# Re-timed attention and feed-forward schedule in the FFN module, with changed PSUM and SBUF buffer counts

A Trainium2 kernel in Tile, reviewed for correctness before it was run.

## The reference

~~~python
import numpy as np
import jax
import jax.numpy as jnp
def _softmax(x, axis=-1):
    return jax.nn.softmax(x, axis=axis)
def _gelu(x):
    return jax.nn.gelu(x, approximate=True)
def _silu(x):
    return jax.nn.silu(x)
def _sigmoid(x):
    return jax.nn.sigmoid(x)
def _layernorm(x, axis=-1, eps=1e-05):
    m = jnp.mean(x, axis=axis, keepdims=True)
    v = jnp.var(x, axis=axis, keepdims=True)
    return (x - m) / jnp.sqrt(v + eps)
def _scatter_add(tgt, idx, src, axis=0):
    return tgt.at[idx].add(src)
def _segment_sum(src, seg, n):
    return jax.ops.segment_sum(src, seg, n)
kernel_name = 'mk_macaron_d1_jaxref_r8_7cb82f'
def setup_inputs(seed: int=0):
    np.random.seed(seed)
    _w = jnp.asarray
    def _L0_attn_setup():
        import jax, jax.numpy as jnp
        import numpy as np
        DIM = 128
        HEADS = 16
        HIDDEN = 512
        EPS_ATTN = 1e-06
        EPS_LN = 1e-05
        def layer_norm(x, g, b):
            mu = jnp.mean(x, axis=-1, keepdims=True)
            var = jnp.var(x, axis=-1, keepdims=True)
            return (x - mu) * jax.lax.rsqrt(var + EPS_LN) * g + b
        key = jax.random.key(seed)
        ks = jax.random.split(key, 8)
        s = 0.02
        return {'x': jax.random.normal(ks[0], (4, 512, DIM), jnp.float32), 'norm1_g': jnp.ones((DIM,), jnp.float32), 'norm1_b': jnp.zeros((DIM,), jnp.float32), 'qkv_w': jax.random.normal(ks[1], (3 * DIM, DIM), jnp.float32) * s, 'proj_w': jax.random.normal(ks[2], (DIM, DIM), jnp.float32) * s, 'proj_b': jnp.zeros((DIM,), jnp.float32), 'norm2_g': jnp.ones((DIM,), jnp.float32), 'norm2_b': jnp.zeros((DIM,), jnp.float32), 'fc1_w': jax.random.normal(ks[3], (HIDDEN, DIM), jnp.float32) * s, 'fc1_b': jnp.zeros((HIDDEN,), jnp.float32), 'fc2_w': jax.random.normal(ks[4], (DIM, HIDDEN), jnp.float32) * s, 'fc2_b': jnp.zeros((DIM,), jnp.float32)}
    _L0_attn_in = _L0_attn_setup()
    def _L0_ffn_setup():
        import jax, jax.numpy as jnp
        import numpy as np
        DIM = 128
        DEPTH = 6
        HEADS = 16
        DIM_HEAD = 64
        WINDOW = 32
        INNER = HEADS * DIM_HEAD
        DIM_INNER = int(DIM * 4 * 2 / 3)
        QK_SCALE = 8.0
        def shift_tokens(t):
            a, s = jnp.split(t, 2, -1)
            s = jnp.pad(s, ((0, 0), (1, 0), (0, 0)))[:, :-1]
            return jnp.concatenate([a, s], -1)
        def l2norm(t):
            return t / jnp.maximum(jnp.linalg.norm(t, axis=-1, keepdims=True), 1e-12)
        def rotate_half(x):
            x1, x2 = jnp.split(x, 2, -1)
            return jnp.concatenate([-x2, x1], -1)
        def rotary_tables(n):
            half = jnp.arange(0, DIM_HEAD, 2, dtype=jnp.float32)
            inv_freq = 1.0 / 10000.0 ** (half / DIM_HEAD)
            t = jnp.arange(n, dtype=jnp.float32)
            freqs = t[:, None] * inv_freq[None, :]
            freqs = jnp.concatenate([freqs, freqs], -1)
            base_scale = (half + 0.4 * DIM_HEAD) / (1.4 * DIM_HEAD)
            power = (t - n // 2) / (WINDOW // 2)
            scale = base_scale[None, :] ** power[:, None]
            scale = jnp.concatenate([scale, scale], -1)
            return (freqs, scale)
        def local_attention(q, k, v):
            b, h, n, d = q.shape
            w = WINDOW
            nw = n // w
            bq = q.reshape(b, h, nw, w, d)
            bk = k.reshape(b, h, nw, w, d)
            bv = v.reshape(b, h, nw, w, d)
            def look(t):
                p = jnp.pad(t, ((0, 0), (0, 0), (1, 0), (0, 0), (0, 0)))
                return jnp.concatenate([p[:, :, :nw], p[:, :, 1:]], axis=3)
            bk2, bv2 = (look(bk), look(bv))
            seq = jnp.arange(n).reshape(nw, w)
            seq_p = jnp.pad(seq, ((1, 0), (0, 0)), constant_values=-1)
            jt = jnp.concatenate([seq_p[:nw], seq_p[1:]], axis=1)
            it = seq[:, :, None]
            jb = jt[:, None, :]
            mask = (it < jb) | (it > jb + w) | (jb == -1)
            sim = jnp.einsum('bhwie,bhwje->bhwij', bq, bk2) * QK_SCALE
            sim = jnp.where(mask, -jnp.finfo(sim.dtype).max, sim)
            attn = jax.nn.softmax(sim, -1)
            out = jnp.einsum('bhwij,bhwje->bhwie', attn, bv2)
            return out.reshape(b, h, n, d)
        def attn_layer(x, Wqkv, qs, ksc, Wo):
            b, n, _ = x.shape
            qkv = x @ Wqkv
            q, k, v = jnp.split(qkv, 3, -1)
            sh = lambda t: t.reshape(b, n, HEADS, DIM_HEAD).transpose(0, 2, 1, 3)
            q, k, v = (sh(q), sh(k), sh(v))
            q = l2norm(q) * qs
            k = l2norm(k) * ksc
            freqs, scale = rotary_tables(n)
            cos, sin = (jnp.cos(freqs), jnp.sin(freqs))
            q = q * cos * scale + rotate_half(q) * sin * scale
            inv = 1.0 / scale
            k = k * cos * inv + rotate_half(k) * sin * inv
            out = local_attention(q, k, v)
            out = out.transpose(0, 2, 1, 3).reshape(b, n, INNER)
            return out @ Wo
        def ffn_layer(x, g, bln, W1, b1, W2, b2):
            mu = x.mean(-1, keepdims=True)
            var = ((x - mu) ** 2).mean(-1, keepdims=True)
            xn = (x - mu) / jnp.sqrt(var + 1e-05) * g + bln
            hg = xn @ W1 + b1
            a, gate = jnp.split(hg, 2, -1)
            return a * jax.nn.gelu(gate, approximate=False) @ W2 + b2
        key = jax.random.key(seed)
        ks = jax.random.split(key, 8)
        B, N = (2, 256)
        init = lambda k, shape: jax.random.normal(k, shape, jnp.float32) * 0.02
        return {'x': jax.random.normal(ks[0], (B, N, DIM), jnp.float32), 'Wqkv': init(ks[1], (DEPTH, DIM, 3 * INNER)), 'q_scale': jnp.ones((DEPTH, DIM_HEAD), jnp.float32), 'k_scale': jnp.ones((DEPTH, DIM_HEAD), jnp.float32), 'Wo': init(ks[2], (DEPTH, INNER, DIM)), 'ln_g': jnp.ones((DEPTH, DIM), jnp.float32), 'ln_b': jnp.zeros((DEPTH, DIM), jnp.float32), 'W1': init(ks[3], (DEPTH, DIM, 2 * DIM_INNER)), 'b1': jnp.zeros((DEPTH, 2 * DIM_INNER), jnp.float32), 'W2': init(ks[4], (DEPTH, DIM_INNER, DIM)), 'b2': jnp.zeros((DEPTH, DIM), jnp.float32)}
    _L0_ffn_in = _L0_ffn_setup()
    _d = {'L0_attn_x': _L0_attn_in['x'], 'L0_attn_norm1_g': _L0_attn_in['norm1_g'], 'L0_attn_norm1_b': _L0_attn_in['norm1_b'], 'L0_attn_qkv_w': _L0_attn_in['qkv_w'], 'L0_attn_proj_w': _L0_attn_in['proj_w'], 'L0_attn_proj_b': _L0_attn_in['proj_b'], 'L0_attn_norm2_g': _L0_attn_in['norm2_g'], 'L0_attn_norm2_b': _L0_attn_in['norm2_b'], 'L0_attn_fc1_w': _L0_attn_in['fc1_w'], 'L0_attn_fc1_b': _L0_attn_in['fc1_b'], 'L0_attn_fc2_w': _L0_attn_in['fc2_w'], 'L0_attn_fc2_b': _L0_attn_in['fc2_b'], 'L0_ffn_Wqkv': _L0_ffn_in['Wqkv'], 'L0_ffn_q_scale': _L0_ffn_in['q_scale'], 'L0_ffn_k_scale': _L0_ffn_in['k_scale'], 'L0_ffn_Wo': _L0_ffn_in['Wo'], 'L0_ffn_ln_g': _L0_ffn_in['ln_g'], 'L0_ffn_ln_b': _L0_ffn_in['ln_b'], 'L0_ffn_W1': _L0_ffn_in['W1'], 'L0_ffn_b1': _L0_ffn_in['b1'], 'L0_ffn_W2': _L0_ffn_in['W2'], 'L0_ffn_b2': _L0_ffn_in['b2']}
    _x0 = _d['L0_attn_x']
    _d['L0_attn_x'] = jax.random.normal(jax.random.fold_in(jax.random.key(seed), 1), (1, 2048, 128), dtype=_x0.dtype)
    del _x0
    return _d
def reference(L0_attn_x, L0_attn_norm1_g, L0_attn_norm1_b, L0_attn_qkv_w, L0_attn_proj_w, L0_attn_proj_b, L0_attn_norm2_g, L0_attn_norm2_b, L0_attn_fc1_w, L0_attn_fc1_b, L0_attn_fc2_w, L0_attn_fc2_b, L0_ffn_Wqkv, L0_ffn_q_scale, L0_ffn_k_scale, L0_ffn_Wo, L0_ffn_ln_g, L0_ffn_ln_b, L0_ffn_W1, L0_ffn_b1, L0_ffn_W2, L0_ffn_b2):
    def _L0_attn_ref(x, norm1_g, norm1_b, qkv_w, proj_w, proj_b, norm2_g, norm2_b, fc1_w, fc1_b, fc2_w, fc2_b):
        import jax, jax.numpy as jnp
        import numpy as np
        DIM = 128
        HEADS = 16
        HIDDEN = 512
        EPS_ATTN = 1e-06
        EPS_LN = 1e-05
        def layer_norm(x, g, b):
            mu = jnp.mean(x, axis=-1, keepdims=True)
            var = jnp.var(x, axis=-1, keepdims=True)
            return (x - mu) * jax.lax.rsqrt(var + EPS_LN) * g + b
        B, N, C = x.shape
        H = HEADS
        d = C // H
        h = layer_norm(x, norm1_g, norm1_b)
        qkv = jnp.einsum('bnc,oc->bno', h, qkv_w)
        qkv = qkv.reshape(B, N, 3, H, d)
        q = jnp.transpose(qkv[:, :, 0], (0, 2, 1, 3))
        k = jnp.transpose(qkv[:, :, 1], (0, 2, 1, 3))
        v = jnp.transpose(qkv[:, :, 2], (0, 2, 1, 3))
        q = jax.nn.elu(q) + 1.0
        k = jax.nn.elu(k) + 1.0
        kv = jnp.einsum('bhnd,bhne->bhde', k, v)
        ksum = jnp.sum(k, axis=2)
        z = 1.0 / (jnp.einsum('bhnd,bhd->bhn', q, ksum) + EPS_ATTN)
        attn_out = jnp.einsum('bhnd,bhde->bhne', q, kv) * z[..., None]
        attn_out = jnp.transpose(attn_out, (0, 2, 1, 3)).reshape(B, N, C)
        attn_out = jnp.einsum('bnc,oc->bno', attn_out, proj_w) + proj_b
        x = x + attn_out
        h = layer_norm(x, norm2_g, norm2_b)
        h = jax.nn.gelu(jnp.einsum('bnc,hc->bnh', h, fc1_w) + fc1_b, approximate=False)
        h = jnp.einsum('bnh,ch->bnc', h, fc2_w) + fc2_b
        return x + h
    def _L0_ffn_ref(x, Wqkv, q_scale, k_scale, Wo, ln_g, ln_b, W1, b1, W2, b2):
        import jax, jax.numpy as jnp
        import numpy as np
        DIM = 128
        DEPTH = 6
        HEADS = 16
        DIM_HEAD = 64
        WINDOW = 32
        INNER = HEADS * DIM_HEAD
        DIM_INNER = int(DIM * 4 * 2 / 3)
        QK_SCALE = 8.0
        def shift_tokens(t):
            a, s = jnp.split(t, 2, -1)
            s = jnp.pad(s, ((0, 0), (1, 0), (0, 0)))[:, :-1]
            return jnp.concatenate([a, s], -1)
        def l2norm(t):
            return t / jnp.maximum(jnp.linalg.norm(t, axis=-1, keepdims=True), 1e-12)
        def rotate_half(x):
            x1, x2 = jnp.split(x, 2, -1)
            return jnp.concatenate([-x2, x1], -1)
        def rotary_tables(n):
            half = jnp.arange(0, DIM_HEAD, 2, dtype=jnp.float32)
            inv_freq = 1.0 / 10000.0 ** (half / DIM_HEAD)
            t = jnp.arange(n, dtype=jnp.float32)
            freqs = t[:, None] * inv_freq[None, :]
            freqs = jnp.concatenate([freqs, freqs], -1)
            base_scale = (half + 0.4 * DIM_HEAD) / (1.4 * DIM_HEAD)
            power = (t - n // 2) / (WINDOW // 2)
            scale = base_scale[None, :] ** power[:, None]
            scale = jnp.concatenate([scale, scale], -1)
            return (freqs, scale)
        def local_attention(q, k, v):
            b, h, n, d = q.shape
            w = WINDOW
            nw = n // w
            bq = q.reshape(b, h, nw, w, d)
            bk = k.reshape(b, h, nw, w, d)
            bv = v.reshape(b, h, nw, w, d)
            def look(t):
                p = jnp.pad(t, ((0, 0), (0, 0), (1, 0), (0, 0), (0, 0)))
                return jnp.concatenate([p[:, :, :nw], p[:, :, 1:]], axis=3)
            bk2, bv2 = (look(bk), look(bv))
            seq = jnp.arange(n).reshape(nw, w)
            seq_p = jnp.pad(seq, ((1, 0), (0, 0)), constant_values=-1)
            jt = jnp.concatenate([seq_p[:nw], seq_p[1:]], axis=1)
            it = seq[:, :, None]
            jb = jt[:, None, :]
            mask = (it < jb) | (it > jb + w) | (jb == -1)
            sim = jnp.einsum('bhwie,bhwje->bhwij', bq, bk2) * QK_SCALE
            sim = jnp.where(mask, -jnp.finfo(sim.dtype).max, sim)
            attn = jax.nn.softmax(sim, -1)
            out = jnp.einsum('bhwij,bhwje->bhwie', attn, bv2)
            return out.reshape(b, h, n, d)
        def attn_layer(x, Wqkv, qs, ksc, Wo):
            b, n, _ = x.shape
            qkv = x @ Wqkv
            q, k, v = jnp.split(qkv, 3, -1)
            sh = lambda t: t.reshape(b, n, HEADS, DIM_HEAD).transpose(0, 2, 1, 3)
            q, k, v = (sh(q), sh(k), sh(v))
            q = l2norm(q) * qs
            k = l2norm(k) * ksc
            freqs, scale = rotary_tables(n)
            cos, sin = (jnp.cos(freqs), jnp.sin(freqs))
            q = q * cos * scale + rotate_half(q) * sin * scale
            inv = 1.0 / scale
            k = k * cos * inv + rotate_half(k) * sin * inv
            out = local_attention(q, k, v)
            out = out.transpose(0, 2, 1, 3).reshape(b, n, INNER)
            return out @ Wo
        def ffn_layer(x, g, bln, W1, b1, W2, b2):
            mu = x.mean(-1, keepdims=True)
            var = ((x - mu) ** 2).mean(-1, keepdims=True)
            xn = (x - mu) / jnp.sqrt(var + 1e-05) * g + bln
            hg = xn @ W1 + b1
            a, gate = jnp.split(hg, 2, -1)
            return a * jax.nn.gelu(gate, approximate=False) @ W2 + b2
        for i in range(DEPTH):
            x = attn_layer(shift_tokens(x), Wqkv[i], q_scale[i], k_scale[i], Wo[i]) + x
            x = ffn_layer(shift_tokens(x), ln_g[i], ln_b[i], W1[i], b1[i], W2[i], b2[i]) + x
        return x
    x = L0_attn_x
    x = x + 0.5 * _L0_ffn_ref(_layernorm(x, axis=-1), L0_ffn_Wqkv, L0_ffn_q_scale, L0_ffn_k_scale, L0_ffn_Wo, L0_ffn_ln_g, L0_ffn_ln_b, L0_ffn_W1, L0_ffn_b1, L0_ffn_W2, L0_ffn_b2)
    x = x + _L0_attn_ref(_layernorm(x, axis=-1), L0_attn_norm1_g, L0_attn_norm1_b, L0_attn_qkv_w, L0_attn_proj_w, L0_attn_proj_b, L0_attn_norm2_g, L0_attn_norm2_b, L0_attn_fc1_w, L0_attn_fc1_b, L0_attn_fc2_w, L0_attn_fc2_b)
    x = x + 0.5 * _L0_ffn_ref(_layernorm(x, axis=-1), L0_ffn_Wqkv, L0_ffn_q_scale, L0_ffn_k_scale, L0_ffn_Wo, L0_ffn_ln_g, L0_ffn_ln_b, L0_ffn_W1, L0_ffn_b1, L0_ffn_W2, L0_ffn_b2)
    return x
_drawn_inputs = setup_inputs
def setup_inputs(seed=0):
    import zlib
    import numpy as np
    out = dict(_drawn_inputs(seed))
    spreads = {'L0_attn_norm1_g': (1.0, 0.6),
     'L0_attn_norm1_b': (0.0, 0.8),
     'L0_attn_proj_b': (0.0, 0.463),
     'L0_attn_norm2_g': (1.0, 0.6),
     'L0_attn_norm2_b': (0.0, 2.0),
     'L0_attn_fc1_b': (0.0, 0.8),
     'L0_attn_fc2_b': (0.0, 0.488),
     'L0_ffn_q_scale': (1.0, 0.6),
     'L0_ffn_k_scale': (1.0, 0.6),
     'L0_ffn_ln_g': (1.0, 0.6),
     'L0_ffn_ln_b': (0.0, 0.8),
     'L0_ffn_b1': (0.0, 0.8),
     'L0_ffn_b2': (0.0, 0.1)}
    factors = {'L0_attn_qkv_w': 8.0,
     'L0_attn_proj_w': 8.0,
     'L0_ffn_W1': 3.649,
     'L0_ffn_W2': 3.584,
     'L0_attn_fc1_w': 2.785}
    for name, (base, spread) in spreads.items():
        noise = np.random.default_rng([zlib.crc32(name.encode()), seed]).standard_normal(out[name].shape)
        drawn = base * np.exp(spread * noise) if base else spread * noise
        out[name] = jnp.asarray(drawn.astype(out[name].dtype))
    for name, factor in factors.items():
        out[name] = (out[name] * factor).astype(out[name].dtype)
    return out
~~~

## The kernel before

This version passed the check below.

~~~python
from contextlib import ExitStack
import concourse.bass as bass
import concourse.tile as tile
from concourse import mybir
from concourse._compat import with_exitstack
F32 = mybir.dt.float32
BF16 = mybir.dt.bfloat16
AF = mybir.ActivationFunctionType
ALU = mybir.AluOpType
AX = mybir.AxisListType
PSUM = bass.MemoryType.PSUM
P = 128
N = 2048
DEPTH = 6
HEADS = 16
DH = 64
INNER = HEADS * DH
WIN = 32
CH = 512
NCH = N // CH
AC = 256
NAC = N // AC
SQ = 64
SK = SQ + WIN
STEPS = 4
DI = 341
LASTI = DI - 2 * P
HID = 512
LN_EPS = 1e-5
@with_exitstack
def kernel_body(ctx: ExitStack, tc: tile.TileContext, a: dict, out: bass.AP):
    nc = tc.nc
    const = ctx.enter_context(tc.tile_pool(name="const", bufs=1))
    xo = const.tile([P, N], F32, name="xo")
    for c in range(NCH):
        nc.sync.dma_start(xo[:, c * CH : (c + 1) * CH], a["xT"][:, c * CH : (c + 1) * CH])
    rot = const.tile([P, 2, 3, AC], F32, name="rot")
    nc.sync.dma_start(rot.rearrange("p s r t -> p (s r t)"), a["rot"])
    qks = const.tile([P, DEPTH, 2, 2], F32, name="qks")
    nc.sync.dma_start(qks.rearrange("p l s h -> p (l s h)"), a["qks"])
    band = const.tile([P, 2, SK], BF16, name="band")
    nc.sync.dma_start(band, a["band"])
    ident_b = const.tile([P, P], BF16, name="ident_b")
    nc.sync.dma_start(ident_b, a["ident_b"])
    sq_consts = const.tile([P, 4, P], F32, name="sq_consts")
    nc.sync.dma_start(sq_consts, a["squares"])
    ident, hmask, sel_r, rot_m = (sq_consts[:, i, :] for i in range(4))
    sel = const.tile([P, 5, 32], F32, name="sel")
    nc.sync.dma_start(sel, a["sel"])
    lvec = const.tile([P, DEPTH, 9], F32, name="lvec")
    nc.sync.dma_start(lvec, a["lvec"])
    avec = const.tile([P, 10], F32, name="avec")
    nc.sync.dma_start(avec, a["avec"])
    mean_w = const.tile([P, P], F32, name="mean_w")
    nc.vector.memset(mean_w, 1.0 / P)
    eps_ln = const.tile([P, 1], F32, name="eps_ln")
    nc.vector.memset(eps_ln, LN_EPS)
    xa = const.tile([P, N + 1], F32, name="xa")
    xf = const.tile([P, N + 1], F32, name="xf")
    for t in (xa, xf):
        nc.gpsimd.memset(t[:, 0:1], 0.0)
    rnk = [const.tile([P, 2, P], F32, name=f"rnk{i}") for i in range(2)]
    for t in rnk:
        nc.gpsimd.memset(t, 0.0)
    def halves(t0, n):
        return ((slice(0, 64), slice(t0, t0 + n)), (slice(64, P), slice(t0 + 1, t0 + n + 1)))
    def mean_var(pool, ps, src, xc, nm):
        mean_ps = ps(f"mean_{nm}")
        nc.tensor.matmul(mean_ps, mean_w, src, start=True, stop=True)
        nc.vector.tensor_tensor(xc, src, mean_ps, ALU.subtract)
        sq = pool.tile([P, CH], F32, tag="lnsq", name=f"lnsq_{nm}", bufs=1)
        nc.scalar.activation(sq, xc, AF.Square)
        return sq
    def variances(sq, var):
        for j in range(4):
            nc.tensor.matmul(
                var[:, j : j + 1], sq[:, j * P : (j + 1) * P], mean_w[:, 0:1],
                start=True, stop=True,
            )
    def broadcast(ps, rstd, nm):
        rb = ps(f"rb_{nm}")
        for j in range(4):
            nc.tensor.matmul(
                rb[:, j * P : (j + 1) * P],
                rstd[:, j : j + 1].to_broadcast([P, P]),
                ident,
                start=True,
                stop=True,
            )
        return rb
    def layernorm(pool, ps, src, name, put):
        xc = pool.tile([P, N], F32, tag="xc", name=f"xc_{name}", bufs=1)
        var_ps = ps(f"var_{name}")
        for c in range(NCH):
            sq = mean_var(pool, ps, src(c), xc[:, c * CH : (c + 1) * CH], f"{name}_{c}")
            variances(sq, var_ps[:, 4 * c : 4 * c + 4])
        rstd = pool.tile([P, 4 * NCH], F32, tag="rstd", name=f"rstd_{name}", bufs=2)
        nc.scalar.activation(rstd, var_ps[:, 0 : 4 * NCH], AF.Sqrt, bias=eps_ln)
        nc.vector.reciprocal(rstd, rstd)
        for c in range(NCH):
            rb = broadcast(ps, rstd[:, 4 * c : 4 * c + 4], f"{name}_{c}")
            put(c, xc[:, c * CH : (c + 1) * CH], rb)
    def ffn_module(m, last):
        with ExitStack() as st:
            wp = st.enter_context(tc.tile_pool(name=f"w{m}", bufs=1))
            def load_qk(l, g):
                w = wp.tile([P, 4, P], F32, tag=f"wqk{g}", name=f"wqk{g}_{m}_{l}")
                nc.sync.dma_start(w, a["Wqk"][l].rearrange("p (g f) -> p g f", g=4)[:, g, :]
                                  .rearrange("p (u f) -> p u f", u=4))
                return w
            def load_v(l, j):
                w = wp.tile([P, CH], F32, tag=f"wv{j}", name=f"wv{j}_{m}_{l}")
                nc.sync.dma_start(w, a["Wv"][l, :, j * CH : (j + 1) * CH])
                return w
            def load_o(l):
                w = wp.tile([P, 8, P], F32, tag="wo", name=f"wo_{m}_{l}")
                nc.sync.dma_start(w, a["Wo"][l].rearrange("(c p) f -> p c f", p=P))
                return w
            def load_ffn(l):
                w1 = wp.tile([P, 2, DI], F32, tag="w1", name=f"w1_{m}_{l}")
                w2 = wp.tile([P, 3, P], F32, tag="w2", name=f"w2_{m}_{l}")
                nc.sync.dma_start(w1, a["W1"][l].rearrange("p (s f) -> p s f", s=2))
                nc.sync.dma_start(
                    w2[:, 0:2, :], a["W2"][l, 0 : 2 * P, :].rearrange("(c p) f -> p c f", p=P)
                )
                nc.sync.dma_start(w2[0:LASTI, 2, :], a["W2"][l, 2 * P : DI, :])
                return w1, w2
            wqk = [load_qk(0, g) for g in range(4)]
            wv = [load_v(0, j) for j in range(2)]
            wo = load_o(0)
            wf = load_ffn(0)
            with ExitStack() as ln:
                lp = ln.enter_context(tc.tile_pool(name=f"ln{m}", bufs=2))
                lps = ln.enter_context(tc.tile_pool(name=f"lps{m}", bufs=4, space=PSUM))
                def put(c, xc, rb):
                    for rows, cols in halves(c * CH, CH):
                        nc.vector.tensor_tensor(xa[rows, cols], xc[rows], rb[rows], ALU.mult)
                layernorm(
                    lp,
                    lambda nm: lps.tile([P, CH], F32, tag="s", name=nm),
                    lambda c: xo[:, c * CH : (c + 1) * CH],
                    f"o{m}",
                    put,
                )
            work = st.enter_context(tc.tile_pool(name=f"work{m}", bufs=2))
            ps_sim = st.enter_context(tc.tile_pool(name=f"ps_sim{m}", bufs=3, space=PSUM))
            ps_small = st.enter_context(tc.tile_pool(name=f"ps_small{m}", bufs=4, space=PSUM))
            ps_ss = st.enter_context(tc.tile_pool(name=f"ps_ss{m}", bufs=1, space=PSUM))
            def small(name):
                return ps_small.tile([P, CH], F32, tag="small", name=name)
            tabs = {}
            def tables(l, s):
                t = work.tile([P, 4, AC], F32, tag="tab", name=f"tab{s}_{m}_{l}", bufs=3)
                for i, (r, half) in enumerate(((0, 0), (1, 0), (2, 1), (0, 1))):
                    nc.gpsimd.tensor_scalar(
                        t[:, i, :], rot[:, s, r, :], qks[:, l, s, half : half + 1], None, ALU.mult
                    )
                tabs[l, s] = t
            chunks = {}
            def chunk(l, c):
                if (l, c) not in chunks:
                    chunks[l, c] = {"nm": f"{m}_{l}_{c}"}
                return chunks[l, c]
            def project(l, c, g, s):
                d = chunk(l, c)
                nm = f"{d['nm']}_{g}"
                if g == 0 and s == 0:
                    d["q"] = work.tile([P, 2, 4, AC], F32, tag="abq", name=f"abq_{nm}", bufs=1)
                if g % 2 == 0 and s == 1:
                    d["k", g // 2] = work.tile(
                        [P, 2, 2, AC], F32, tag="abk", name=f"abk_{nm}", bufs=3
                    )
                xs = xa[:, c * AC : (c + 1) * AC]
                ps = small(f"p{s}_{nm}")
                ps3 = ps.rearrange("p (u t) -> p u t", u=2)
                for u in range(2):
                    nc.tensor.matmul(
                        ps3[:, u, :], wqk[g][:, 2 * s + u, :], xs, start=True, stop=True
                    )
                prod = work.tile([P, 2, 2, AC], F32, tag="prod", name=f"prod{s}_{nm}", bufs=2)
                nc.vector.tensor_tensor(
                    prod,
                    ps3.unsqueeze(2).to_broadcast([P, 2, 2, AC]),
                    tabs[l, s].rearrange("p (u v) t -> p u v t", u=2),
                    ALU.mult,
                )
                sq = work.tile([P, 2, AC], F32, tag="sq", name=f"sq{s}_{nm}", bufs=4)
                nc.scalar.activation(sq, ps3, AF.Square)
                d["sq", g, s] = sq
                to = d["q"][:, :, g, :] if s == 0 else d["k", g // 2][:, :, g % 2, :]
                nc.gpsimd.tensor_tensor(to, prod[:, 0], prod[:, 1], ALU.add)
                if c == NAC - 1 and s == 1 and l + 1 < DEPTH:
                    wqk[g] = load_qk(l + 1, g)
            def square_sums(l, c, g):
                d = chunk(l, c)
                if g == 0:
                    d["ss"] = ps_ss.tile([P, CH], F32, tag="ss", name=f"ss_{d['nm']}")
                for u in range(4):
                    nc.tensor.matmul(
                        d["ss"][32 * u : 32 * u + 32, 0:AC],
                        sel[:, g, :],
                        d["sq", g, u // 2][:, u % 2, :],
                        start=(g == 0), stop=(g == 3),
                    )
            def values_proj(l, c, i):
                d = chunk(l, c)
                t, j = divmod(i, 2)
                ti = 2 * c + t
                nm = f"{d['nm']}_{i}"
                if j == 0:
                    d["v", t] = work.tile([P, INNER], F32, tag="v", name=f"v_{nm}", bufs=2)
                v = d["v", t]
                ps = small(f"pv_{nm}")
                nc.tensor.matmul(ps, xa[:, ti * P : (ti + 1) * P], wv[j], start=True, stop=True)
                nc.scalar.copy(v[:, j * CH : (j + 1) * CH], ps)
                if c == NAC - 1 and t == 1 and l + 1 < DEPTH:
                    wv[j] = load_v(l + 1, j)
            def values_windows(l, c, t):
                d = chunk(l, c)
                ti = 2 * c + t
                nm = f"{d['nm']}_{t}"
                v = d["v", t]
                ve = work.tile([SK, INNER], F32, tag="ve", name=f"ve_{nm}", bufs=2)
                vo = work.tile([SK, INNER], F32, tag="vo", name=f"vo_{nm}", bufs=2)
                if ti == 0:
                    nc.gpsimd.memset(ve[0:WIN, :], 0.0)
                else:
                    vp = d["v", 0] if t else chunks[l, c - 1]["v", 1]
                    nc.sync.dma_start(ve[0:WIN, :], vp[96:P, :])
                nc.sync.dma_start(ve[WIN:SK, :], v[0:64, :])
                nc.sync.dma_start(vo, v[WIN:P, :])
                d["vs", t] = (ve, vo)
            def gather_q(l, c):
                d = chunk(l, c)
                h = work.tile([P, 8, AC], F32, tag="hq", name=f"hq_{d['nm']}")
                d["hq"] = h
                for j in range(4):
                    for u in range(2):
                        r = 64 * (j % 2) + 32 * u
                        nc.sync.dma_start(
                            h[r : r + 32, j // 2 :: 2, :], d["q"][32 * j : 32 * j + 32, u]
                        )
            def gather_k(l, c, g2):
                d = chunk(l, c)
                if g2 == 0:
                    d["hk"] = work.tile([P, 8, WIN + AC], F32, tag="hk", name=f"hk_{d['nm']}")
                for j in range(4):
                    for u in range(2):
                        r = 64 * (j % 2) + 32 * u
                        first = 4 * g2 + j // 2
                        nc.sync.dma_start(
                            d["hk"][r : r + 32, first : first + 3 : 2, WIN:],
                            d["k", g2][32 * j : 32 * j + 32, u],
                        )
            def norms_a(l, c):
                d = chunk(l, c)
                nm = d["nm"]
                ss = work.tile([P, AC], F32, tag="ss", name=f"sss_{nm}", bufs=1)
                nc.vector.tensor_copy(ss, d["ss"][:, 0:AC])
                d["sss"] = ss
            def norms_b(l, c):
                d = chunk(l, c)
                nm, ss = d["nm"], d["sss"]
                nt = small(f"nt_{nm}")
                for t in range(2):
                    nc.tensor.matmul(
                        nt[:, 32 * t : 32 * t + 32], ss[:, t * P : (t + 1) * P], sel[:, 4, :],
                        start=True, stop=True,
                    )
                n = work.tile([P, 2, 2, HEADS], F32, tag="n", name=f"n_{nm}", bufs=1)
                nc.vector.tensor_scalar(
                    n.rearrange("p t s h -> p (t s h)"), nt[:, 0:64], 1e-24, None, ALU.max
                )
                d["n"] = n
            def norms_c(l, c):
                d = chunk(l, c)
                nm, n = d["nm"], d["n"]
                nc.scalar.activation(n, n, AF.Sqrt)
                rq = work.tile([P, 2, HEADS], F32, tag="rq", name=f"rq_{nm}", bufs=2)
                nc.vector.reciprocal(rq, n[:, :, 0, :])
                d["rq"] = rq
                rk = rnk[c % 2]
                nc.vector.reciprocal(
                    rk.rearrange("p t (g r) -> p t g r", g=4)[:, :, :, 0:4],
                    n[:, :, 1, :].rearrange("p t (g j) -> p t g j", g=4),
                )
            def spread_norms(l, c):
                d = chunk(l, c)
                nm = d["nm"]
                rt = small(f"rt_{nm}")
                for t in range(2):
                    nc.tensor.transpose(rt[:, t * P : (t + 1) * P], rnk[c % 2][:, t, :], ident)
                rts = work.tile([P, AC], F32, tag="rts", name=f"rts_{nm}", bufs=1)
                nc.vector.tensor_copy(rts, rt[:, 0:AC])
                d["rts"] = rts
            def scale_keys(l, c, g2):
                d = chunk(l, c)
                nm, rts = d["nm"], d["rts"]
                rs = [small(f"r_{nm}_{2 * g2 + i}") for i in range(2)]
                for i in range(2):
                    rows = slice(32 * (2 * g2 + i), 32 * (2 * g2 + i) + 32)
                    nc.tensor.matmul(
                        rs[i][:, 0:AC], sel_r[rows, :], rts[rows, :], start=True, stop=True
                    )
                for i in range(2):
                    k = d["k", g2][:, :, i, :]
                    nc.vector.tensor_tensor(
                        k, k, rs[i][:, 0:AC].unsqueeze(1).to_broadcast([P, 2, AC]), ALU.mult
                    )
                gather_k(l, c, g2)
            def earlier_keys(l, c):
                d = chunk(l, c)
                first = d["hk"][:, :, 0:WIN]
                if c == 0:
                    nc.gpsimd.memset(first, 0.0)
                    return
                ps = small(f"pk_{d['nm']}")
                ps3 = ps[:, 0 : 8 * WIN].rearrange("p (h t) -> p h t", h=8)
                nc.tensor.matmul(
                    ps3, rot_m, chunks[l, c - 1]["hk"][:, :, AC:], start=True, stop=True
                )
                nc.scalar.copy(first, ps3)
            def similarities(l, c, step):
                d = chunk(l, c)
                t, h8 = divmod(step, 2)
                nm = f"{d['nm']}_{step}"
                mask = band[:, 0 if 2 * c + t == 0 else 1, :].unsqueeze(1).to_broadcast([P, 4, SK])
                sims = [ps_sim.tile([P, CH], F32, tag="sim", name=f"sim_{nm}_{p}") for p in range(2)]
                sims = [s[:, 0 : 4 * SK].rearrange("p (i k) -> p i k", k=SK) for s in sims]
                for par in range(2):
                    nc.tensor.matmul(
                        sims[par], ident_b, mask, start=True, stop=False, skip_group_check=True
                    )
                for i in range(4):
                    for s in range(2):
                        for par in range(2):
                            rows = slice(64 * par, 64 * par + 64)
                            at = t * P + SQ * s
                            nc.tensor.matmul(
                                sims[par][SQ * s : SQ * s + SQ, i, :],
                                d["hq"][rows, 4 * h8 + i, at : at + SQ],
                                d["hk"][rows, 4 * h8 + i, at : at + SK],
                                start=False, stop=True, skip_group_check=True,
                            )
                d["sims", step] = sims
                st8 = work.tile([P, 2, 2, 4], F32, tag="st8", name=f"st8_{nm}", bufs=3)
                d["st8", step] = st8
                rq = d["rq"][:, t, 8 * h8 : 8 * h8 + 8].rearrange("p (i r) -> p r i", r=2)
                for par in range(2):
                    nc.vector.tensor_reduce(
                        st8[:, 0, par, :], sims[par], AX.X, ALU.max, negate=True
                    )
                    nc.vector.tensor_tensor(
                        st8[:, 0, par, :], st8[:, 0, par, :], rq[:, par, :], ALU.mult
                    )
            def exponentials(l, c, step, par):
                d = chunk(l, c)
                t, h8 = divmod(step, 2)
                if par == 0:
                    d["e", step] = work.tile(
                        [P, 2, 4, SK], F32, tag="e", name=f"e_{d['nm']}_{step}", bufs=3
                    )
                e, st8 = d["e", step], d["st8", step]
                rq = d["rq"][:, t, 8 * h8 : 8 * h8 + 8].rearrange("p (i r) -> p r i", r=2)
                for i in range(4):
                    nc.scalar.activation(
                        e[:, par, i, :], d["sims", step][par][:, i, :], AF.Exp,
                        bias=st8[:, 0, par, i : i + 1],
                        scale=rq[:, par, i : i + 1],
                        accum_out=st8[:, 1, par, i : i + 1],
                    )
            def normalised(l, c, step):
                d = chunk(l, c)
                st8 = d["st8", step]
                nc.vector.reciprocal(st8[:, 1], st8[:, 1])
                ef = d["e", step].rearrange("p r i k -> p (r i) k")
                nc.gpsimd.tensor_tensor(
                    ef, ef,
                    st8[:, 1].rearrange("p r i -> p (r i)").unsqueeze(2).to_broadcast([P, 8, SK]),
                    ALU.mult,
                )
            def transposed(l, c, step, par):
                d = chunk(l, c)
                nm = f"{d['nm']}_{step}"
                if par == 0:
                    d["eT", step] = work.tile([SK, 8, P], F32, tag="eT", name=f"eT_{nm}")
                te = small(f"te_{nm}_{par}")
                te3 = te.rearrange("p (i q) -> p i q", q=P)
                for i in range(4):
                    nc.tensor.transpose(te3[0:SK, i, :], d["e", step][:, par, i, :], ident)
                nc.vector.tensor_copy(d["eT", step][:, 4 * par : 4 * par + 4, :], te3[0:SK])
            def values(l, c, step):
                d = chunk(l, c)
                t, h8 = divmod(step, 2)
                nm = f"{d['nm']}_{step}"
                if h8 == 0:
                    d["oT", t] = work.tile([P, 8, P], F32, tag="oT", name=f"oT_{nm}", bufs=3)
                av = small(f"av_{nm}")
                av3 = av.rearrange("p (i q) -> p i q", q=P)
                for i in range(4):
                    for s in range(2):
                        for par in range(2):
                            h = 8 * h8 + 2 * i + par
                            nc.tensor.matmul(
                                av3[64 * par : 64 * par + 64, i, SQ * s : SQ * s + SQ],
                                d["vs", t][s][:, h * DH : (h + 1) * DH],
                                d["eT", step][:, 4 * par + i, SQ * s : SQ * s + SQ],
                                start=True, stop=True,
                            )
                nc.scalar.copy(d["oT", t][:, 4 * h8 : 4 * h8 + 4, :], av3)
            def output(l, c, t):
                nonlocal wo
                d = chunk(l, c)
                y = small(f"y_{d['nm']}_{t}")
                for i in range(8):
                    nc.tensor.matmul(
                        y[:, 0:P], wo[:, i, :], d["oT", t][:, i, :], start=(i == 0), stop=(i == 7)
                    )
                for rows, cols in halves(c * AC + t * P, P):
                    nc.vector.tensor_tensor(xf[rows, cols], y[rows, 0:P], xa[rows, cols], ALU.add)
                if t == 1 and c == NAC - 1 and l + 1 < DEPTH:
                    wo = load_o(l + 1)
            def feed_forward(l, f):
                nonlocal wf
                nm = f"{m}_{l}_{f}"
                t0 = f * CH
                xc = work.tile([P, CH], F32, tag="xc", name=f"xc_{nm}", bufs=1)
                sq = mean_var(work, small, xf[:, t0 : t0 + CH], xc, nm)
                yield
                var = small(f"var_{nm}")
                variances(sq, var)
                yield
                rstd = work.tile([P, 4], F32, tag="rstd", name=f"rstd_{nm}", bufs=2)
                nc.scalar.activation(rstd, var[:, 0:4], AF.Sqrt, bias=eps_ln)
                nc.vector.reciprocal(rstd, rstd)
                yield
                rb = broadcast(small, rstd, nm)
                nc.vector.tensor_tensor(xc, xc, rb, ALU.mult)
                nc.gpsimd.tensor_scalar(
                    xc, xc, lvec[:, l, 0:1], lvec[:, l, 1:2], ALU.mult, ALU.add
                )
                yield
                w1, w2 = wf
                h = work.tile([P, 3, CH], F32, tag="h", name=f"h_{nm}", bufs=1)
                for j in range(3):
                    r = P if j < 2 else LASTI
                    ps = [small(f"pf_{nm}_{j}_{s}") for s in range(2)]
                    for s in (1, 0):
                        nc.tensor.matmul(
                            ps[s][:r], w1[:, s, j * P : j * P + r], xc, start=True, stop=True
                        )
                    gate = work.tile([P, CH], F32, tag="gate", name=f"gate_{nm}_{j}", bufs=1)
                    nc.scalar.activation(
                        gate[:r], ps[1][:r], AF.Gelu, bias=lvec[:r, l, 6 + j : 7 + j]
                    )
                    nc.vector.scalar_tensor_tensor(
                        h[:r, j, :], ps[0][:r], lvec[:r, l, 3 + j : 4 + j], gate[:r],
                        ALU.add, ALU.mult,
                    )
                    yield
                y = small(f"yf_{nm}")
                for j in range(3):
                    r = P if j < 2 else LASTI
                    nc.tensor.matmul(
                        y, w2[:r, j, :], h[:r, j, :], start=(j == 0), stop=(j == 2)
                    )
                for rows, cols in halves(t0, CH):
                    nc.vector.scalar_tensor_tensor(
                        xa[rows, cols], y[rows], lvec[rows, l, 2:3], xf[rows, cols],
                        ALU.add, ALU.add,
                    )
                if l + 1 == DEPTH:
                    at = slice(t0, t0 + CH)
                    for rows, cols in halves(t0, CH):
                        nc.vector.scalar_tensor_tensor(
                            xo[rows, at], xa[rows, cols], 0.5, xo[rows, at], ALU.mult, ALU.add
                        )
                    if last:
                        nc.sync.dma_start(out[:, at], xo[:, at])
                elif f == NCH - 1:
                    wf = load_ffn(l + 1)
            plan = {}
            def at(step, pos, fn, *args):
                plan.setdefault(step, []).append((pos, len(plan[step]) if step in plan else 0, fn, args))
            def more(gen):
                next(gen, None)
            per = STEPS * NAC
            for l in range(DEPTH):
                for c in range(NAC):
                    t0 = per * l + STEPS * c
                    if c == 0:
                        at(t0 - 10, 46, tables, l, 0)
                        at(t0 - 8, 46, tables, l, 1)
                    for g in range(4):
                        for s in range(2):
                            at(t0 - 7 + g, 20 + 2 * s, project, l, c, g, s)
                        at(t0 - 7 + g, 70, square_sums, l, c, g)
                        at(t0 - 3 + g, 50, values_proj, l, c, g)
                    for t in range(2):
                        at(t0 - 2 + 2 * t, 62, values_windows, l, c, t)
                    at(t0 - 3, 1, gather_q, l, c)
                    at(t0 - 3, 2, norms_a, l, c)
                    at(t0 - 3, 24, norms_b, l, c)
                    at(t0 - 2, 5, norms_c, l, c)
                    at(t0 - 2, 26, spread_norms, l, c)
                    at(t0 - 2, 52, scale_keys, l, c, 0)
                    at(t0 - 2, 58, scale_keys, l, c, 1)
                    at(t0 - 1, 56, earlier_keys, l, c)
                    for s in range(STEPS):
                        at(t0 + s, 10, similarities, l, c, s)
                        at(t0 + s, 12, exponentials, l, c, s, 0)
                        at(t0 + s, 25, exponentials, l, c, s, 1)
                        at(t0 + s, 45, normalised, l, c, s)
                        at(t0 + s + 1, 40, transposed, l, c, s, 0)
                        at(t0 + s + 1, 41, transposed, l, c, s, 1)
                        at(t0 + s + 1, 60, values, l, c, s)
                    for t in range(2):
                        at(t0 + 3 + 2 * t, 55, output, l, c, t)
                for f in range(NCH):
                    gen = feed_forward(l, f)
                    t0 = per * l + 8 * f
                    for step, pos in (
                        (10, 57), (11, 57), (11, 66), (12, 57),
                        (14, 57), (16, 57), (18, 57), (20, 57),
                    ):
                        at(t0 + step, pos, more, gen)
            with tc.manual_schedule():
                for step in sorted(plan):
                    for _, _, fn, args in sorted(plan[step], key=lambda it: it[:2]):
                        fn(*args)
    def linear_module():
        with ExitStack() as st:
            wp = st.enter_context(tc.tile_pool(name="wl", bufs=1))
            work = st.enter_context(tc.tile_pool(name="workl", bufs=2))
            ps_small = st.enter_context(tc.tile_pool(name="ps_l", bufs=7, space=PSUM))
            ps_kv = st.enter_context(tc.tile_pool(name="ps_kv", bufs=1, space=PSUM))
            x = xa
            def small(name):
                return ps_small.tile([P, CH], F32, tag="small", name=name)
            wqkv = wp.tile([P, 3 * P], F32, name="wl_qkv")
            nc.sync.dma_start(wqkv, a["qkv_wT"])
            wproj = wp.tile([P, P], F32, name="wl_proj")
            nc.sync.dma_start(wproj, a["proj_wT"])
            wf1 = wp.tile([P, HID], F32, name="wl_fc1")
            nc.sync.dma_start(wf1, a["fc1_wT"])
            wf2 = wp.tile([P, HID // P, P], F32, name="wl_fc2")
            nc.sync.dma_start(wf2, a["fc2_wT"].rearrange("(c p) f -> p c f", p=P))
            qT = wp.tile([P, N], F32, name="wl_qT")
            def elu1(dst, src, n, nm):
                lo = work.tile([P, CH], F32, tag="lo", name=f"lo_{nm}")
                lo = lo[:, 0:n]
                nc.vector.tensor_scalar(lo, src, 0.0, None, ALU.min)
                nc.scalar.activation(lo, lo, AF.Exp)
                nc.vector.scalar_tensor_tensor(dst, src, 0.0, lo, ALU.max, ALU.add)
            def put0(c, xc, rb):
                nc.vector.tensor_tensor(x[:, c * CH : (c + 1) * CH], xc, rb, ALU.mult)
            layernorm(work, small, lambda c: xo[:, c * CH : (c + 1) * CH], "ol", put0)
            kv_ps = ps_kv.tile([P, CH], F32, tag="kv", name="kv_ps")
            def put1(c, xc, rb):
                hn = work.tile([P, CH], F32, tag="hn", name=f"hn1_{c}")
                nc.vector.tensor_tensor(hn, xc, rb, ALU.mult)
                nc.gpsimd.tensor_scalar(hn, hn, avec[:, 0:1], avec[:, 1:2], ALU.mult, ALU.add)
                ps = small(f"plq_{c}")
                nc.tensor.matmul(ps, wqkv[:, 0:P], hn, start=True, stop=True)
                elu1(qT[:, c * CH : (c + 1) * CH], ps, CH, f"q{c}")
                for j in range(4):
                    ps = small(f"plkv_{c}_{j}")
                    nc.tensor.matmul(
                        ps[:, 0 : 2 * P], hn[:, j * P : (j + 1) * P], wqkv[:, P : 3 * P],
                        start=True, stop=True,
                    )
                    k = work.tile([P, P], F32, tag="lk", name=f"lk_{c}_{j}")
                    elu1(k, ps[:, 0:P], P, f"k{c}_{j}")
                    v = work.tile([P, P + 1], F32, tag="lv", name=f"lv_{c}_{j}")
                    nc.gpsimd.memset(v[:, P : P + 1], 1.0)
                    nc.scalar.copy(v[:, 0:P], ps[:, P : 2 * P])
                    first, final = c == 0 and j == 0, c == NCH - 1 and j == 3
                    nc.tensor.matmul(kv_ps[:, 0 : P + 1], k, v, start=first, stop=final)
            layernorm(work, small, lambda c: x[:, c * CH : (c + 1) * CH], "l1", put1)
            kv = wp.tile([P, P], F32, name="wl_kv")
            nc.vector.tensor_tensor(kv, kv_ps[:, 0:P], hmask, ALU.mult)
            ksum = wp.tile([P, 1], F32, name="wl_ksum")
            nc.vector.tensor_copy(ksum, kv_ps[:, P : P + 1])
            km = wp.tile([P, P], F32, name="wl_km")
            nc.vector.tensor_scalar(km, hmask, ksum, None, ALU.mult)
            for c in range(NCH):
                cols = slice(c * CH, (c + 1) * CH)
                num, den = small(f"pln_{c}"), small(f"pld_{c}")
                nc.tensor.matmul(num, kv, qT[:, cols], start=True, stop=True)
                nc.tensor.matmul(den, km, qT[:, cols], start=True, stop=True)
                z = work.tile([P, CH], F32, tag="z", name=f"z_{c}")
                nc.vector.tensor_scalar(z, den, 1e-6, None, ALU.add)
                nc.vector.reciprocal(z, z)
                nc.vector.tensor_tensor(z, num, z, ALU.mult)
                y = small(f"ply_{c}")
                nc.tensor.matmul(y, wproj, z, start=True, stop=True)
                nc.vector.scalar_tensor_tensor(
                    x[:, cols], y, avec[:, 2:3], x[:, cols], ALU.add, ALU.add
                )
            def put2(c, xc, rb):
                cols = slice(c * CH, (c + 1) * CH)
                hn = work.tile([P, CH], F32, tag="hn", name=f"hn2_{c}")
                nc.vector.tensor_tensor(hn, xc, rb, ALU.mult)
                nc.gpsimd.tensor_scalar(hn, hn, avec[:, 3:4], avec[:, 4:5], ALU.mult, ALU.add)
                h = work.tile([P, HID // P, CH], F32, tag="lh", name=f"lh_{c}")
                for j in range(HID // P):
                    ps = small(f"pl1_{c}_{j}")
                    nc.tensor.matmul(ps, wf1[:, j * P : (j + 1) * P], hn, start=True, stop=True)
                    nc.scalar.activation(h[:, j, :], ps, AF.Gelu, bias=avec[:, 6 + j : 7 + j])
                y = small(f"pl2_{c}")
                for j in range(HID // P):
                    nc.tensor.matmul(
                        y, wf2[:, j, :], h[:, j, :], start=(j == 0), stop=(j == HID // P - 1)
                    )
                res = work.tile([P, CH], F32, tag="res", name=f"res_{c}")
                nc.vector.scalar_tensor_tensor(
                    res, y, avec[:, 5:6], x[:, cols], ALU.add, ALU.add
                )
                nc.gpsimd.tensor_tensor(xo[:, cols], xo[:, cols], res, ALU.add)
            layernorm(work, small, lambda c: x[:, c * CH : (c + 1) * CH], "l2", put2)
    def no_earlier():
        nc.gpsimd.memset(xa[64:P, 0:1], 0.0)
    ffn_module(0, False)
    linear_module()
    no_earlier()
    ffn_module(1, True)
def _shape_constants():
    import ml_dtypes
    import numpy as np
    freqs = np.arange(0, DH, 2, dtype=np.float64)
    inv = 1.0 / 10000.0 ** (freqs / DH)
    base = (freqs + 0.4 * DH) / (1.4 * DH)
    t = np.arange(AC, dtype=np.float64)[None, :]
    ang = inv[:, None] * t
    scale = base[:, None] ** ((t - AC // 2) / (WIN // 2))
    cos, sin = np.cos(ang), np.sin(ang)
    rot = np.stack(
        [
            np.stack([8.0 * cos * scale, 8.0 * sin * scale, -8.0 * sin * scale], 1),
            np.stack([cos / scale, sin / scale, -sin / scale], 1),
        ],
        1,
    )
    rot = np.tile(rot.reshape(32, -1), (4, 1)).astype(np.float32)
    back = base ** (AC / (WIN // 2))
    c, s = np.diag(back * np.cos(AC * inv)), np.diag(back * np.sin(AC * inv))
    one = np.block([[c, -s], [s, c]])
    rot_m = np.kron(np.eye(2), one)
    i, j = np.arange(SQ)[:, None], np.arange(SK)[None, :]
    near = (j >= i) & (j <= i + WIN)
    usual = np.concatenate([near, near], 0)
    first = np.concatenate([near & (j >= WIN), near], 0)
    band = np.where(np.stack([first, usual], 1), 0.0, -(2.0**100)).astype(ml_dtypes.bfloat16)
    r = np.arange(P)
    sel_r = (r[:, None] % 32 == r[None, :] // 32).astype(np.float64)
    squares = np.stack(
        [r[:, None] == r[None, :], r[:, None] // 8 == r[None, :] // 8, sel_r, rot_m], 1
    ).astype(np.float32)
    sel = np.zeros((P, 5, 32), np.float32)
    for g in range(4):
        sel[r, g, 4 * g + r // 32] = 1.0
    for u in range(4):
        for h in range(HEADS):
            sel[32 * u + h, 4, HEADS * (u // 2) + h] = 1.0
    return {
        "rot": rot,
        "band": band,
        "ident_b": np.eye(P).astype(ml_dtypes.bfloat16),
        "squares": squares,
        "sel": sel,
    }
def _laid_out(i):
    import numpy as np
    g = {k: np.asarray(v) for k, v in i.items()}
    a = _shape_constants()
    a["xT"] = g["L0_attn_x"][0].T
    w = g["L0_ffn_Wqkv"]
    qk = w[:, :, : 2 * INNER].reshape(DEPTH, P, 2, 4, 4, 2, 32)
    a["Wqk"] = qk.transpose(0, 1, 3, 2, 5, 4, 6).reshape(DEPTH, P, 2 * INNER)
    a["Wv"] = w[:, :, 2 * INNER :]
    a["Wo"] = g["L0_ffn_Wo"]
    a["W1"], a["W2"] = g["L0_ffn_W1"], g["L0_ffn_W2"]
    qks = np.stack([g["L0_ffn_q_scale"], g["L0_ffn_k_scale"]], 1).reshape(DEPTH, 2, 2, 32)
    a["qks"] = np.tile(qks.transpose(3, 0, 1, 2).reshape(32, -1), (4, 1))
    b1 = np.zeros((DEPTH, 6, P), np.float32)
    for s in range(2):
        for j in range(3):
            r = P if j < 2 else LASTI
            at = s * DI + j * P
            b1[:, 3 * s + j, :r] = g["L0_ffn_b1"][:, at : at + r]
    lvec = [g["L0_ffn_ln_g"][:, None], g["L0_ffn_ln_b"][:, None], g["L0_ffn_b2"][:, None], b1]
    a["lvec"] = np.concatenate(lvec, 1).transpose(2, 0, 1)
    names = ["norm1_g", "norm1_b", "proj_b", "norm2_g", "norm2_b", "fc2_b"]
    avec = [g[f"L0_attn_{n}"][None] for n in names] + [g["L0_attn_fc1_b"].reshape(HID // P, P)]
    a["avec"] = np.concatenate(avec, 0).T
    a["qkv_wT"], a["proj_wT"] = g["L0_attn_qkv_w"].T, g["L0_attn_proj_w"].T
    a["fc1_wT"], a["fc2_wT"] = g["L0_attn_fc1_w"].T, g["L0_attn_fc2_w"].T
    return {k: np.ascontiguousarray(v) for k, v in a.items()}
def kernel(**inputs):
    import numpy as np
    import concourse.bacc as bacc
    from concourse.bass_utils import run_bass_kernel_spmd
    nc = bacc.Bacc("TRN2", target_bir_lowering=False, num_devices=1)
    arrays, aps = {}, {}
    for name, v in _laid_out(inputs).items():
        arrays[f"in_{name}"] = v
        aps[name] = nc.dram_tensor(
            f"in_{name}", v.shape, mybir.dt.from_np(v.dtype), kind="ExternalInput"
        ).ap()
    out = nc.dram_tensor("out_xT", (P, N), F32, kind="ExternalOutput").ap()
    with tile.TileContext(nc) as tc:
        kernel_body(tc, aps, out)
    r = run_bass_kernel_spmd(nc, [arrays], core_ids=[0])
    return np.ascontiguousarray(r.results[0]["out_xT"].T)[None]
~~~

## The change

The change reorders the software pipeline inside `ffn_module` so that work of one kind on the scalar engine falls closer together, such as the feed-forward `Sqrt` right behind the key-norm `Sqrt`. It also moves `similarities`, `exponentials` and the norm stages later in a step. One PSUM bank moves from the similarity pool to the general pool. `xc` is double-buffered so that consecutive feed-forward blocks can overlap, and `rts` shares a slot with the square sums to pay for part of it.

~~~diff
--- before.py
+++ after.py
@@ -142,10 +142,10 @@
                     f"o{m}",
                     put,
                 )
             work = st.enter_context(tc.tile_pool(name=f"work{m}", bufs=2))
-            ps_sim = st.enter_context(tc.tile_pool(name=f"ps_sim{m}", bufs=3, space=PSUM))
-            ps_small = st.enter_context(tc.tile_pool(name=f"ps_small{m}", bufs=4, space=PSUM))
+            ps_sim = st.enter_context(tc.tile_pool(name=f"ps_sim{m}", bufs=2, space=PSUM))
+            ps_small = st.enter_context(tc.tile_pool(name=f"ps_small{m}", bufs=5, space=PSUM))
             ps_ss = st.enter_context(tc.tile_pool(name=f"ps_ss{m}", bufs=1, space=PSUM))
             def small(name):
                 return ps_small.tile([P, CH], F32, tag="small", name=name)
             tabs = {}
@@ -289,9 +289,9 @@
                 nm = d["nm"]
                 rt = small(f"rt_{nm}")
                 for t in range(2):
                     nc.tensor.transpose(rt[:, t * P : (t + 1) * P], rnk[c % 2][:, t, :], ident)
-                rts = work.tile([P, AC], F32, tag="rts", name=f"rts_{nm}", bufs=1)
+                rts = work.tile([P, AC], F32, tag="ss", name=f"rts_{nm}", bufs=1)
                 nc.vector.tensor_copy(rts, rt[:, 0:AC])
                 d["rts"] = rts
             def scale_keys(l, c, g2):
                 d = chunk(l, c)
@@ -423,9 +423,9 @@
             def feed_forward(l, f):
                 nonlocal wf
                 nm = f"{m}_{l}_{f}"
                 t0 = f * CH
-                xc = work.tile([P, CH], F32, tag="xc", name=f"xc_{nm}", bufs=1)
+                xc = work.tile([P, CH], F32, tag="xc", name=f"xc_{nm}", bufs=2)
                 sq = mean_var(work, small, xf[:, t0 : t0 + CH], xc, nm)
                 yield
                 var = small(f"var_{nm}")
                 variances(sq, var)
@@ -499,19 +499,19 @@
                     for t in range(2):
                         at(t0 - 2 + 2 * t, 62, values_windows, l, c, t)
                     at(t0 - 3, 1, gather_q, l, c)
                     at(t0 - 3, 2, norms_a, l, c)
-                    at(t0 - 3, 24, norms_b, l, c)
-                    at(t0 - 2, 5, norms_c, l, c)
-                    at(t0 - 2, 26, spread_norms, l, c)
-                    at(t0 - 2, 52, scale_keys, l, c, 0)
-                    at(t0 - 2, 58, scale_keys, l, c, 1)
-                    at(t0 - 1, 56, earlier_keys, l, c)
+                    at(t0 - 3, 31, norms_b, l, c)
+                    at(t0 - 2, 23, norms_c, l, c)
+                    at(t0 - 2, 42, spread_norms, l, c)
+                    at(t0 - 2, 59, scale_keys, l, c, 0)
+                    at(t0 - 1, 5, scale_keys, l, c, 1)
+                    at(t0 - 1, 58, earlier_keys, l, c)
                     for s in range(STEPS):
-                        at(t0 + s, 10, similarities, l, c, s)
-                        at(t0 + s, 12, exponentials, l, c, s, 0)
-                        at(t0 + s, 25, exponentials, l, c, s, 1)
-                        at(t0 + s, 45, normalised, l, c, s)
+                        at(t0 + s, 25, similarities, l, c, s)
+                        at(t0 + s, 30, exponentials, l, c, s, 0)
+                        at(t0 + s, 51, exponentials, l, c, s, 1)
+                        at(t0 + s, 56, normalised, l, c, s)
                         at(t0 + s + 1, 40, transposed, l, c, s, 0)
                         at(t0 + s + 1, 41, transposed, l, c, s, 1)
                         at(t0 + s + 1, 60, values, l, c, s)
                     for t in range(2):
@@ -519,10 +519,10 @@
                 for f in range(NCH):
                     gen = feed_forward(l, f)
                     t0 = per * l + 8 * f
                     for step, pos in (
-                        (10, 57), (11, 57), (11, 66), (12, 57),
-                        (14, 57), (16, 57), (18, 57), (20, 57),
+                        (11, 57), (12, 57), (14, 24), (15, 57),
+                        (16, 57), (18, 57), (20, 57), (22, 57),
                     ):
                         at(t0 + step, pos, more, gen)
             with tc.manual_schedule():
                 for step in sorted(plan):
~~~

## The check

The check is the build for the chip, then a run in the instruction-level simulator with its race detector on. The run must end, and the outputs must be finite and agree with the reference within bounds. The ways it can end:

A. it passes
B. a data race: two accesses to the same memory (SBUF, PSUM or DRAM) that nothing orders, a PSUM bank conflict among them
C. a semaphore race: a wait that different increments can meet, or an increment or clear that is not ordered with a wait and can change what the wait sees
D. deadlock or hang: instructions wait on each other for ever, whether the build finds the cycle, the simulator stops, or the run times out
E. NaN or inf turns up in an output or on the way
F. wrong values: finite, but they differ from the reference by more than the check allows
G. a read of memory that was never written or still holds another tile's data, or an access out of bounds
H. the build refuses the kernel: no space, an operand or instruction that the hardware rules do not allow, or a check of the builder such as low-precision accumulation
I. the chip stops the program with an error

## The review, before the run

The body runs under `tc.manual_schedule()`, so the sorted plan is the program order. Two things can break: a consumer placed before its producer, or more live tiles of one tag than `bufs`. Below, T = 32l + 4c, and (step, pos) is a place in the plan.

**PSUM banks.** The pools now take 2 + 5 + 1 = 8 banks, which is all that the Trainium skill's "PSUM — Partial Sum Buffer" gives. The `lps` pool is closed before they open.

**`sim`, 2 slots.** `similarities` at (T+s, 25) takes both. The last readers are `exponentials` at pos 30 and 51 of the same step. The next pair is first written at pos 25 of the next step, so two are live and two exist.

**`small`, 5 slots.** The new long hold is `var`, written at (8f+12, 57) and read by the `Sqrt` at (8f+14, 24). Many `small` tiles come and go in between. Every other user finishes with its tiles inside one call, and the widest (`scale_keys`, one `j` of the feed-forward) hold two. The peak is at most 3 of 5. This relies on slots coming from a pool of free ones; strict rotation would stall behind `var`.

**`ss`, 1 slot, now shared.** The sums live from (T-3, 2) to `norms_b` at (T-3, 31). `rts` lives from (T-2, 42) to the second `scale_keys` at (T-1, 5). The next chunk's `norms_a` is at (T+1, 2). The intervals are disjoint.

**`abk`, 3 slots.** The second key tile now lives until (T-1, 5). The next chunk's first tile comes at (T-3, 22), making three. Its second comes at (T-1, 22), after both old ones are done.

**`xc`, 2 slots.** Block f uses it from step 8f+11 to `j`=2 at 8f+20, and block f+1 starts at 8f+19, so two are live.

**Other feed-forward tags.** `lnsq` spans 11–12. `h` spans 16–22, with the next at 24. `rstd` spans 14–15. All fit.

**Other attention tags.** `rq` has two live. `hk` has two, the older freed by `earlier_keys` at (T+3, 58) before the allocation at (T+6, 59). `e` has two of three. `n`, `st8`, `eT` and `oT` fit. `v`, `ve`, `vo`, `hq`, `tab` and `abq` keep their counts.

**Order inside attention.** The norm chain runs `norms_a` (T-3, 2), `norms_b` (T-3, 31), `norms_c` (T-2, 23), `spread_norms` (T-2, 42), `scale_keys` (T-2, 59) and (T-1, 5), `earlier_keys` (T-1, 58). The first `similarities` follows at (T, 25). `normalised` at 56 follows the second `exponentials` at 51. Every value is produced first.

**Order across layers.**
- The last output a block needs is at 8f+9, and `mean_var` is at 8f+11.
- The block writes `xa` at (8f+22, 57). The next layer's first `project` of those columns is at 8f+25, so it reads new values.
- The last old-layer readers of those columns, including upper column t0+512, are at 8f+9 or earlier.
- `wf` is reloaded at 32l+46, and the next layer unpacks it at 32l+48.
- The eight `more` calls match seven yields plus the tail.

**Deadlock.** With the counts above, each wait points at an earlier instruction in program order, the sync DMA queue included. No cycle can form.

**SBUF space, the least trusted place.** Raw bytes per partition are about 36,972 for constants, 20,648 for weights and 154,336 for `work`: 211,956. Padding to 32 bytes brings it to about 212,130. The Trainium skill's "SBUF — State Buffer" gives about 208 KiB usable, or 212,992. The net growth is 1 KiB (+2,048 for `xc`, −1,024 for `rts`), and under 1 KiB remains. Keeping a separate `rts` would have overflowed. Coarser 128-byte padding would land almost exactly on the limit.

**Numerics and reads.** No arithmetic, operand shape or dtype changed. `rnk` is still written before its transpose, and the mask matmul still starts each similarity bank. No new unwritten read or PSUM sharing appears.

Chances: A 85%, B 1%, C 1%, D 4%, E 1%, F 2%, G 1%, H 5%, I 0%.

Forecast: A.

## The result

The version passed the check. It also gave the right result on a Trainium2 chip.

## An earlier try

An earlier version of this change deadlocked:

~~~text
DeadlockException: Deadlock detected!
Tile xc_0_0_1_2686 (needed by I-2689, InstTensorTensor from kernel.py::70) is waiting for a slot of tag 'xc' of pool 'work0' (bufs=1); all of that tag's slots are held by xc_0_0_0_1736.
Tile ve_0_0_5_1_2816 (needed by I-2818, InstDMACopy from kernel.py::229) is waiting for a slot of tag 've' of pool 'work0' (bufs=2); all of that tag's slots are held by ve_0_0_4_1_2334, ve_0_0_5_0_2582.
If the tiles on a line above must be live at the same time, raise bufs= for their tag or give some of them another tag.
  line 711, in kernel: with tile.TileContext(nc) as tc:
~~~

From that version to this one:

~~~diff
--- before.py
+++ after.py
@@ -290,7 +290,7 @@
                 rt = small(f"rt_{nm}")
                 for t in range(2):
                     nc.tensor.transpose(rt[:, t * P : (t + 1) * P], rnk[c % 2][:, t, :], ident)
-                rts = work.tile([P, AC], F32, tag="rts", name=f"rts_{nm}", bufs=1)
+                rts = work.tile([P, AC], F32, tag="ss", name=f"rts_{nm}", bufs=1)
                 nc.vector.tensor_copy(rts, rt[:, 0:AC])
                 d["rts"] = rts
             def scale_keys(l, c, g2):
@@ -424,7 +424,7 @@
                 nonlocal wf
                 nm = f"{m}_{l}_{f}"
                 t0 = f * CH
-                xc = work.tile([P, CH], F32, tag="xc", name=f"xc_{nm}", bufs=1)
+                xc = work.tile([P, CH], F32, tag="xc", name=f"xc_{nm}", bufs=2)
                 sq = mean_var(work, small, xf[:, t0 : t0 + CH], xc, nm)
                 yield
                 var = small(f"var_{nm}")
~~~

## Which parts matter

Each of these was run through the same check:

- the change without its part at lines 146 to 147 (from `ps_sim = st.enter_context(tc.tile_pool(name=f"ps_sim{m}", bufs=3, spac`) of the kernel before: passed the check
- the change without its part at lines 293 to 293 (from `rts = work.tile([P, AC], F32, tag="rts", name=f"rts_{nm}", bufs=1)`) of the kernel before: was refused by the build ("ValueError: Not enough space for pool "work0" with 151.75 kb per partition, max_allocated=0 in MemoryType.SB. There was 151.4375 kb per partition left /   Pool allocated at kernel.py:145 /   line 712, in kernel: kernel_body(tc, aps, out)")
- the change without its part at lines 427 to 427 (from `xc = work.tile([P, CH], F32, tag="xc", name=f"xc_{nm}", bufs=1)`) of the kernel before: deadlocked ("DeadlockException: Deadlock detected! / Tile xc_0_0_1_2686 (needed by I-2689, InstTensorTensor from kernel.py::70) is waiting for a slot of tag 'xc' of pool 'work0' (bufs=1); all of that tag's slots are held by xc_0_0_0_1736. / Tile ve_0_0_5_1_2816 (needed by I-2818, InstDMACopy from kernel.py::229) is waiting for a slot of tag 've' of pool 'work0' (bufs=2); all of that tag's slots are held by ve_0_0_4_1_2334, ve_0_0_5_0_2582.")

## Why

`tc.manual_schedule()` runs the plan in sorted order, so the thing to check for each access is where its writer and readers stand in that plan. Write (step, pos) for a place, T = 32l + 4c.

**`xc`, decided by a run.** In module 0, layer 0, block f=0 writes `xc` at (11, 57). Its last reader, the `j`=2 matmul, is at (20, 57). Block f=1 writes its own `xc` through the subtract in `mean_var` at (19, 57).

With one slot, the waiter comes first in code order: the subtract at step 19 needs a slot whose last reader stands at step 20. That reader sits behind work that also needs the stalled vector engine, such as the copies in `transposed` at (20, 40). The run without this part deadlocked on exactly this pair.

The kernel before got by with one slot because f=0's `j`=2 and f=1's `mean_var` were both at (18, 57), in that order. With `bufs=2`, block f=2 starts at step 27, after f=0 has finished.

**The `ve` line in that message is a consequence.** `ve_0_0_5_1` is first written at (20, 62). Its holder `ve_0_0_4_1` has its last readers at (20, 60), earlier in code but after the stuck subtract. The `ve` count never changed, and the wait is gone.

**SBUF space, decided by a run.** With a separate `rts` the build wanted 151.75 kb and had 151.4375. Sharing tag `ss` saves 1 KiB, which gives 150.75 KiB and about 704 bytes to spare. The final size was not printed.

**Sharing `ss`.** The sums live from (T-3, 2) to (T-3, 31). `rts` lives from (T-2, 42) to (T-1, 5). The next chunk's `norms_a` is at (T+1, 2). Moving the second `scale_keys` behind (T+1, 2) would make a write wait for a later reader (not run).

**PSUM counts.** `sim` needs two slots: the pair written at pos 25 is last read at pos 51 of the same step. Moving the second `exponentials` past the next step's pos 25 would stall a two-slot pool (not run). Counted in code order, the `small` pool holds `var` from 8f+12 to 8f+14 and at most two more tiles. The version with 3 and 4 banks also passed, so the bank move is not what keeps the result right.

**`abk`.** At (T-3, 22) all three slots are live. The next tile, at (T-1, 22), comes after both `scale_keys` calls.

**Values across layers.** Block f writes `xa` at 8f+22 of its layer. The next layer first projects those columns at 8f+25. `wf` is reloaded at 32l+46 and unpacked at 32l+48. With a tail moved past those places, the next layer would take old activations or old weights in plain program order, which could give finite wrong values (not run).

**Not settled.** No run shows whether the new order is faster. The limits of the other tags come from counting, not from runs.

## On a chip

The Trainium skill's "ScalarE: Activation LUTs" says the chip evaluates `Sqrt`, `Exp` and `Gelu` from piecewise cubic tables that are not exact in fp32, so a simulator pass alone may leave the effect of that error open. The right result on a Trainium2 chip shows that it was small enough for this version and these inputs.

## The review in hindsight

The forecast was right. Two steps decided it, and the runs bear out both. "Block f uses it from step 8f+11 to `j`=2 at 8f+20, and block f+1 starts at 8f+19, so two are live" gives the exact pair that deadlocks when `xc` has one slot. "Keeping a separate `rts` would have overflowed" is what the build said.

The claim of a peak of at most 3 in `small` agrees with the run that kept four slots.

One small flaw is in the space count. It left 862 bytes free, while the build's message implies about 704, so either the byte total or the assumed limit of 212,992 was off by some 158 bytes; the message does not show which. The margin was thin enough that the slip could have mattered with one more small tile.

## What to carry to other kernels

When a stage of a hand-ordered pipeline moves, compare the next trip's first write of each tag with the last read of the trip that holds the slot. If the write now comes first in code order, that tag may need another slot, as `xc` did here. Then add up the space again: a second buffer may fit only if two tiles with disjoint lifetimes share a tag, and those lifetimes must be checked in the same order.
